# A change to a kernel

A Trainium2 kernel in raw Bass for eight cores. Each change is traced through the code before it is run; then its result is given, and at the end why.

## The inputs

From the reference program:

~~~python
kernel_name = 'mk_prb_d1_jaxref_2048_3d7a72'
def setup_inputs(seed: int = 0):
    np.random.seed(seed)
    _w = jnp.asarray
    def _L0_attn_setup():
        import jax, jax.numpy as jnp
        import numpy as np
        EMBED_DIM = 2048
        NUM_HEADS = 16
        HEAD_DIM = EMBED_DIM // NUM_HEADS
        SCALE = HEAD_DIM ** (-0.5)
        NEG = -9000000000000000.0
        def _act_quant(x):
            s = 127.0 / jnp.clip(jnp.max(jnp.abs(x), axis=-1, keepdims=True), 1e-05)
            return jnp.clip(jnp.round(x * s), -128.0, 127.0) / s
        def _weight_quant(w):
            s = 1.0 / jnp.clip(jnp.mean(jnp.abs(w)), 1e-05)
            return jnp.clip(jnp.round(w * s), -1.0, 1.0) / s
        def _bitlinear(x, w):
            xq = x + jax.lax.stop_gradient(_act_quant(x) - x)
            wq = w + jax.lax.stop_gradient(_weight_quant(w) - w)
            return jnp.einsum('bnc,oc->bno', xq, wq)
        key = jax.random.key(seed)
        k1, k2, k3 = jax.random.split(key, 3)
        x = jax.random.normal(k1, (2, 2048, EMBED_DIM), dtype=jnp.float32)
        w_qkv = jax.random.normal(k2, (3 * EMBED_DIM, EMBED_DIM), dtype=jnp.float32) * EMBED_DIM ** (-0.5)
        w_proj = jax.random.normal(k3, (EMBED_DIM, EMBED_DIM), dtype=jnp.float32) * EMBED_DIM ** (-0.5)
        return {'x': x, 'w_qkv': w_qkv, 'w_proj': w_proj}
    _L0_attn_in = _L0_attn_setup()
    def _L0_ffn_setup():
        import jax, jax.numpy as jnp
        import numpy as np
        EPS_LN = 1e-05
        EPS_ACT = 1e-05
        EPS_W = 1e-08
        def _layer_norm(x):
            mu = jnp.mean(x, axis=-1, keepdims=True)
            xc = x - mu
            var = jnp.mean(xc * xc, axis=-1, keepdims=True)
            return xc * jax.lax.rsqrt(var + EPS_LN)
        def _activation_quant(x):
            scale = 127.0 / jnp.clip(jnp.max(jnp.abs(x), axis=-1, keepdims=True), EPS_ACT)
            return jnp.clip(jnp.round(x * scale), -128, 127) / scale
        def _weight_quant(w):
            scale = jnp.clip(jnp.mean(jnp.abs(w)), EPS_W)
            return jnp.clip(jnp.round(w / scale), -1, 1) * scale
        def _bitlinear(x, w, b):
            xn = _layer_norm(x)
            xq = _activation_quant(xn)
            wq = _weight_quant(w)
            return jnp.einsum('bsd,fd->bsf', xq, wq) + b
        key = jax.random.key(seed)
        k1, k2, k3, k4, k5 = jax.random.split(key, 5)
        d_model, d_ff = (2048, 8192)
        B, S = (4, 2048)
        x = jax.random.normal(k1, (B, S, d_model), dtype=jnp.float32)
        lim1 = 1.0 / np.sqrt(d_model)
        lim2 = 1.0 / np.sqrt(d_ff)
        w1 = jax.random.uniform(k2, (d_ff, d_model), jnp.float32, -lim1, lim1)
        b1 = jax.random.uniform(k3, (d_ff,), jnp.float32, -lim1, lim1)
        w2 = jax.random.uniform(k4, (d_model, d_ff), jnp.float32, -lim2, lim2)
        b2 = jax.random.uniform(k5, (d_model,), jnp.float32, -lim2, lim2)
        return {'x': x, 'w1': w1, 'b1': b1, 'w2': w2, 'b2': b2}
    _L0_ffn_in = _L0_ffn_setup()
    _d = {
        "L0_attn_x": _L0_attn_in["x"],
        "L0_attn_w_qkv": _L0_attn_in["w_qkv"],
        "L0_attn_w_proj": _L0_attn_in["w_proj"],
        "L0_ffn_w1": _L0_ffn_in["w1"],
        "L0_ffn_b1": _L0_ffn_in["b1"],
        "L0_ffn_w2": _L0_ffn_in["w2"],
        "L0_ffn_b2": _L0_ffn_in["b2"],
    }
    _x0 = _d["L0_attn_x"]
    _d["L0_attn_x"] = jax.random.normal(jax.random.fold_in(jax.random.key(seed), 1), (4, 2048, 2048), dtype=_x0.dtype)
    del _x0
    return _d
~~~

## The kernel

This version passes the check below. Parts that the changes do not touch are left out, as marked.

~~~python
import contextlib
import numpy as np
import ml_dtypes
import concourse.bass as bass
import concourse.mybir as mybir
from concourse.bass_utils import run_bass_kernel_spmd
F32 = mybir.dt.float32
BF16 = mybir.dt.bfloat16
I32 = mybir.dt.int32
AF = mybir.ActivationFunctionType
ALU = mybir.AluOpType
AX = mybir.AxisListType.X
P = 128
C = 2048
F = 8192
# ... lines 16 to 18 left out
CC = C // P
FC = F // P
NT = NOWN // P
NP = 8
NG = 8
# ... lines 24 to 31 left out
NSLOT = NG * 16
NA = 48
N1 = 64
NPJ = 16
N2 = 64
LASTUNIT = (3, 5, 9, 11, 19, 19)
class Sig:
    def __init__(self, nc, name, before, book):
        self.sem = nc.alloc_semaphore(name)
        self.n = 0
        self.before = before.get(name, {}) if before else None
        self.named = book.setdefault(name, {})
    def up(self, key=None, by=1):
        self.n += by
        if key is not None:
            self.named[key] = self.n
        return by
    def at(self, key):
        return 1 if self.before is None else self.before[key]
class Ring:
# ... lines 52 to 54 left out
    def sem(self, k):
        return self.sems[k % self.n]
    def full(self, k):
        return 16 * (k // self.n + 1)
def nblk(i):
    return 2 * i + 2
def slot_of(sg):
    g, s = divmod(sg, 16)
    return g, s // 8, ORDER[s % 8]
def fillers(s):
    return range(20 * s // 16, 20 * (s + 1) // 16)
def chunks(u):
    return range(32 * (u - 4) // 28, 32 * (u - 3) // 28) if u >= 4 else range(0)
# ... lines 68 to 73 stand in the diff
    x_all = nc.dram_tensor("x_all", [TALL, C], F32, kind="ExternalInput")
    wa = nc.dram_tensor("wa", [NA, P, 2048], F32, kind="ExternalInput")
    wp = nc.dram_tensor("wp", [NPJ, P, 2048], F32, kind="ExternalInput")
    w1 = nc.dram_tensor("w1", [N1, P, 2048], F32, kind="ExternalInput")
    w2 = nc.dram_tensor("w2", [N2, P, 2048], F32, kind="ExternalInput")
    b1 = nc.dram_tensor("b1", [P, F], F32, kind="ExternalInput")
    b2 = nc.dram_tensor("b2", [P, C], F32, kind="ExternalInput")
# ... lines 81 to 83 left out
    out = nc.dram_tensor("out", [NOWN, C], F32, kind="ExternalOutput")
    xf_d = nc.dram_tensor("xf_d", [NT, P, C], BF16, kind="Internal")
    o_d = nc.dram_tensor("o_d", [NOWN, C], BF16, kind="Internal")
    h_d = nc.dram_tensor("h_d", [NOWN, F], BF16, kind="Internal")
# ... lines 88 to 100 left out
    ones = const("ones", P, F32, 4)
# ... lines 102 to 115 left out
    wsc = const("wsc", 24, F32, 4)
    qs = const("qs", 8, F32, 4)
    dqv = const("dqv", 16, F32, 4)
    dq1 = const("dq1", 8, F32, 4)
    dqp = const("dqp", 8, F32, 4)
# ... lines 121 to 126 left out
    hsum = const("hsum", 128, F32, 4)
    hsq = const("hsq", 128, F32, 4)
# ... lines 129 to 131 left out
    def at(name, cols, dt, kb):
        return nc.alloc_sbuf_tensor_at(name, [P, cols], dt, offset=MAP + int(kb * KB))
    xqT = at("xqT", CC * TALL, BF16, 0)
# ... lines 135 to 146 left out
    xs = [at(f"xs{i}", C, F32, xkb[i]) for i in range(8)]
    xqb = [at(f"xqb{i}", C, BF16, 104 + 4 * i) for i in range(2)]
    yf = at("yf", C, F32, 112)
# ... lines 150 to 162 stand in the diff
    ar = [at(f"ar{i}", 512, F32, 176 + 2 * i) for i in range(4)]
    qb = [at(f"qb{i}", 2048, BF16, 184 + 4 * i) for i in range(2)]
# ... lines 165 to 174 stand in the diff
        xT = [st.enter_context(nc.psum_tensor(f"xT{i}", [P, 1024], BF16)) for i in range(6)]
    with contextlib.ExitStack() as st:
        st.enter_context(nc.psum_tensor("xT_again", [P, 3072], F32))
        bcp = st.enter_context(nc.psum_tensor("bcp", [P, 512], F32))
        scp = st.enter_context(nc.psum_tensor("scp", [P, 512], F32))
    with contextlib.ExitStack() as st:
# ... lines 181 to 183 left out
        ac = [st.enter_context(nc.psum_tensor(f"ac{i}", [P, 512], F32)) for i in range(2)]
    with contextlib.ExitStack() as st:
        bk = [st.enter_context(nc.psum_tensor(f"bk{i}", [P, 512], F32)) for i in range(8)]
    with contextlib.ExitStack() as st:
        st.enter_context(nc.psum_tensor("bk_again", [P, 2048], F32))
# ... lines 189 to 195 left out
    ld_xf = ring("ld_xf", 8)
    st_o = ring("st_o", 2)
    ld_b1 = ring("ld_b1", 2)
    ld_b2 = ring("ld_b2", 2)
    ld_o = ring("ld_o", 2)
    st_h = ring("st_h", 4)
# ... lines 202 to 209 left out
    v_small = sig("v_small")
# ... lines 211 to 213 left out
    v_tern = sig("v_tern")
# ... lines 215 to 217 left out
    v_z = sig("v_z")
    v_run = sig("v_run")
    v_qp = sig("v_qp")
    v_hq = sig("v_hq")
    v_acc = sig("v_acc")
    v_out = sig("v_out")
    a_sum = sig("a_sum")
# ... lines 225 to 227 left out
    a_o = sig("a_o")
    a_h = sig("a_h")
    a_sq = sig("a_sq")
# ... lines 231 to 237 left out
    p_sc = sig("p_sc")
    p_u = sig("p_u")
# ... lines 240 to 242 left out
    p_f = sig("p_f")
# ... lines 244 to 257 left out
    def piece_dst(n, lo, hi):
        if n < NA:
            return wq[n % 6][:, lo:hi]
        if n < NA + N1 + NPJ:
            f, k = divmod(n - NA, 4)
            return wr[f % 2][:, k * 2048 + lo:k * 2048 + hi]
        return w2q[(n - NA - N1 - NPJ) % 4][:, lo:hi]
    with nc.Block() as block:
        @block.sync
        def _(s):
# ... lines 268 to 270 left out
            for n in range(NA):
                if n == 0:
                    s.wait_ge(ld_x.sem(3), ld_x.full(3))
                if n >= 5:
                    s.wait_ge(a_sum.sem, a_sum.at(n - 5))
                dst = (ws + ss)[n % 5]
                s.dma_start(out=dst[:, :], in_=wa[n, :, :]).then_inc(ld_sum.sem(n), 16)
            def load_piece(n):
                if n < 3:
                    s.wait_ge(a_sum.sem, a_sum.at(45 + n))
                else:
                    s.wait_ge(v_tern.sem, v_tern.at((n - 3, 1)))
# ... lines 283 to 295 stand in the diff
            for b in range(2 * NT):
                s.wait_ge(st_hq.sem(b), st_hq.full(b))
                s.dma_start(out=hqT[2 + b // NT][b % NT][:, :], in_=hq_d[b, :, :]).then_inc(ld_hq.sem(b), 16)
                if b % 4 == 3:
                    load_piece(NA + 84 + b // 4)
            for n in range(NA + 88, NA + N1 + NPJ + N2):
                load_piece(n)
        @block.gpsimd
        def _(g):
# ... lines 305 to 317 left out
            def store_o(gr):
                g.wait_ge(a_o.sem, a_o.at(16 * gr + 15))
                g.dma_start(out=bass.AP(o_d, gr * 256, [[C, P], [P * C, NT], [1, 256]]),
                            in_=os_[gr % 2][:, :]).then_inc(st_o.sem(gr), 16)
            for n in range(N1 + NPJ + N2):
                if n < 2:
                    g.wait_ge(a_sum.sem, a_sum.at(43 + n))
# ... lines 325 to 333 stand in the diff
                g.dma_start(out=b1s[f % 2][:, :], in_=b1[:, f * 512:(f + 1) * 512]).then_inc(ld_b1.sem(f), 16)
# ... lines 335 to 348 stand in the diff
                g.wait_ge(a_h.sem, a_h.at(u))
                g.dma_start(out=h_d[t * P:(t + 1) * P, f * 512:(f + 1) * 512],
                            in_=hr[u % 4][:, :]).then_inc(st_h.sem(u), 16)
            g.wait_ge(a_sq.sem, a_sq.at(127))
# ... lines 353 to 355 left out
            def store_acc(u):
                g.wait_ge(v_acc.sem, v_acc.at(u))
                g.dma_start(out=acc_d[u, :, :], in_=ar[u % 4][:, :]).then_inc(st_acc.sem(u), 16)
# ... lines 359 to 366 left out
            def load_xr(k):
                o, t = divmod(k, NT)
# ... lines 369 to 376 left out
            def load_acc(k):
                if k >= 8:
                    g.wait_ge(st_out.sem(k - 8), st_out.full(k - 8))
                g.dma_start(out=ao[k % 8][:, :], in_=acc_d[k, :, :]).then_inc(ld_acc.sem(k), 16)
            def add_x(k):
                o = k // NT
                g.wait_ge(ld_xr.sem(k), ld_xr.full(k))
                g.wait_ge(ld_b2.sem(o), ld_b2.full(o))
                g.tensor_tensor(xr[k % 4][:, :], xr[k % 4][:, :], b2s[o % 2][:, :],
                                ALU.add).then_inc(g_xs.sem, g_xs.up(k))
                g.wait_ge(ld_acc.sem(k), ld_acc.full(k))
# ... lines 388 to 390 left out
            g.wait_ge(p_f.sem, p_f.at((19, 7)))
            for k in range(28, 32):
                g.wait_ge(st_acc.sem(k), st_acc.full(k))
            for b in range(14, 16):
                g.wait_ge(st_hq.sem(b), st_hq.full(b))
# ... lines 396 to 419 left out
            for t in range(NT):
                g.wait_ge(st_out.sem(24 + t), st_out.full(24 + t))
        @block.vector
        def _(v):
            def tern_half(n, h):
                lo, hi = h * 1024, (h + 1) * 1024
                if n < NA:
                    col = 0
                    if h == 0 and n >= 6:
                        v.wait_ge(p_u.sem, p_u.at((n // 6 - 1, LASTUNIT[n % 6])))
# ... lines 430 to 436 stand in the diff
                else:
                    col = 3
                    m = n - NA - N1 - NPJ
                    if h == 0 and m < 4:
                        v.wait_ge(p_f.sem, p_f.at((18, 7)))
                    elif h == 0 and m % 16 == 3:
                        v.wait_ge(p_f2.sem, p_f2.at(m // 16 * NT - 1))
                    elif h == 0:
                        v.wait_ge(p_w2.sem, p_w2.at(m - 4))
                if h == 0:
                    v.wait_ge(ld_w.sem(n), ld_w.full(n))
                near = wi[n % 3][:, lo:hi]
                v.tensor_scalar(near, ws[n % 3][:, lo:hi], wsc[:, 4 + col:5 + col], 1.0, ALU.mult,
                                ALU.min).then_inc(v_tern.sem, v_tern.up())
                v.wait_ge(v_tern.sem, v_tern.n)
                v.tensor_scalar(piece_dst(n, lo, hi), near, -1.0, None,
                                ALU.max).then_inc(v_tern.sem, v_tern.up((n, h)))
            def wscale_sum(col, lo, hi):
                v.wait_ge(a_sum.sem, a_sum.at(hi - 1))
                v.reduce_sum(wsc[:, 12 + col:13 + col], cs[:, lo:hi],
                             axis=AX).then_inc(v_small.sem, v_small.up(("wsum", col)))
            def wscale_fin(col, src, count, eps):
                v.wait_ge(p_sc.sem, p_sc.at(col))
                v.tensor_scalar(wsc[:, col:col + 1], src, 1.0 / count, eps, ALU.mult,
                                ALU.max).then_inc(v_small.sem, v_small.up())
                v.wait_ge(v_small.sem, v_small.n)
                v.reciprocal(wsc[:, 4 + col:5 + col], wsc[:, col:col + 1]).then_inc(
                    v_small.sem, v_small.up(("wsc", col)))
                v.wait_ge(v_small.sem, v_small.n)
            v.memset(kc[:, 0:1], MAGIC).then_inc(v_small.sem, v_small.up())
            v.memset(kc[:, 1:2], LNEPS).then_inc(v_small.sem, v_small.up("kc"))
            v.memset(ones[:, :], 1.0).then_inc(v_small.sem, v_small.up("ones"))
            def x_stats(p):
                for j in range(2):
                    t = 2 * p + j
                    v.wait_ge(ld_x.sem(t), ld_x.full(t))
# ... lines 473 to 568 left out
            v.tensor_tensor(wsc[:, 16:17], wsc[:, 0:1], wsc[:, 0:1], ALU.mult).then_inc(v_small.sem, v_small.up())
            v.wait_ge(v_small.sem, v_small.n)
            v.tensor_scalar(qs[:, 0:8], amq[:, 0:24:3], wsc[:, 16:17], SCALE, ALU.mult,
                            ALU.mult).then_inc(v_small.sem, v_small.up())
            v.tensor_scalar(dqv[:, 0:16:2], amq[:, 0:24:3], wsc[:, 0:1], None,
                            ALU.mult).then_inc(v_small.sem, v_small.up())
            v.tensor_scalar(dqv[:, 1:16:2], amq[:, 1:24:3], wsc[:, 0:1], None,
                            ALU.mult).then_inc(v_small.sem, v_small.up("dqv"))
            def k_evac(gr, j):
                hd, ch = (0, j) if j < 4 else (1, j - 6)
                v.wait_ge(p_u.sem, p_u.at((gr, j)))
                v.tensor_tensor(kT[2 * (gr % 2) + hd][:, ch * 512:(ch + 1) * 512], ac[(20 * gr + j) % 2][:, :],
                                bck[:, ch * 512:(ch + 1) * 512], ALU.mult).then_inc(v_k.sem, v_k.up((gr, j)))
            v.wait_ge(v_bck.sem, v_bck.n)
            v.wait_ge(v_small.sem, v_small.n)
            for n, evacs in ((0, ()), (1, (0, 1)), (2, (2, 3)), (3, (6, 7)), (4, (8, 9)), (5, ()), (6, ()),
                             (7, ()), (8, ()), (9, ())):
                tern_half(n, 0)
                tern_half(n, 1)
                for j in evacs:
                    k_evac(0, j)
            def pT_copy(sg, b):
                gr, hd, i = slot_of(sg)
                nb_ = min(8, nblk(i) - 8 * b) * P
                v.wait_ge(p_t.sem, p_t.at((sg, b)))
                if b == 0 and sg >= 2:
# ... lines 595 to 600 stand in the diff
                    pT_copy(sg - 2, 1)
                if sg < NSLOT:
                    gr, hd, i = slot_of(sg)
                    if sg == 80:
                        wscale_sum(1, NA, NA + N1)
# ... lines 606 to 611 stand in the diff
                    v.tensor_reduce(mx[:, sg % 2:sg % 2 + 1], sp_[:, 0:nblk(i) * P], op=ALU.max, axis=AX,
                                    negate=True).then_inc(v_nb.sem, v_nb.up())
                    v.wait_ge(v_nb.sem, v_nb.n)
                    v.tensor_tensor(nb[:, sg % 2:sg % 2 + 1], mx[:, sg % 2:sg % 2 + 1], qs[:, i:i + 1],
                                    ALU.mult).then_inc(v_nb.sem, v_nb.up(sg))
                if 1 <= sg <= NSLOT:
                    pT_copy(sg - 1, 0)
                    v.wait_ge(a_exp.sem, a_exp.at(sg - 1))
                    if sg >= 5:
                        v.wait_ge(a_o.sem, a_o.at(sg - 5))
                    v.reciprocal(rinv[:, (sg - 1) % 4:(sg - 1) % 4 + 1],
                                 rsum[:, (sg - 1) % 4:(sg - 1) % 4 + 1]).then_inc(v_nb.sem, v_nb.up(("ri", sg - 1)))
                if g < 7:
# ... lines 625 to 661 stand in the diff
                                apply_absolute_value=True).then_inc(v_small.sem, v_small.up())
                v.wait_ge(v_small.sem, v_small.n)
                v.tensor_scalar(qst[:, 8 + q:9 + q], qst[:, q:q + 1], ACTEPS, 1.0 / 127.0, ALU.max,
                                ALU.mult).then_inc(v_small.sem, v_small.up())
                v.wait_ge(v_small.sem, v_small.n)
                v.reciprocal(qst[:, 16 + q:17 + q], qst[:, 8 + q:9 + q]).then_inc(
                    v_small.sem, v_small.up(("qp", q)))
            def qp_quant(q):
                v.wait_ge(a_qy.sem, a_qy.at(q))
                if q >= 2:
# ... lines 672 to 688 stand in the diff
            v.tensor_reduce(hst[:, 0:8], bass.AP(rmx, 0, [[NT * 512, P], [512, NT], [1, 512]]), op=ALU.max,
                            axis=AX).then_inc(v_small.sem, v_small.up())
            v.tensor_reduce(hst[:, 8:16], bass.AP(rmn, 0, [[NT * 512, P], [512, NT], [1, 512]]), op=ALU.min,
                            axis=AX).then_inc(v_small.sem, v_small.up())
            v.wait_ge(a_sq.sem, a_sq.at(127))
            v.tensor_reduce(hst[:, 16:24], bass.AP(hsum, 0, [[128, P], [16, NT], [1, 16]]), op=ALU.add,
                            axis=AX).then_inc(v_small.sem, v_small.up())
            v.tensor_reduce(hst[:, 24:32], bass.AP(hsq, 0, [[128, P], [16, NT], [1, 16]]), op=ALU.add,
                            axis=AX).then_inc(v_small.sem, v_small.up())
            v.wait_ge(v_small.sem, v_small.n)
            v.tensor_scalar(hst[:, 16:24], hst[:, 16:24], 1.0 / F, None, ALU.mult).then_inc(
                v_small.sem, v_small.up())
            v.wait_ge(v_small.sem, v_small.n)
            v.tensor_tensor(hst[:, 32:40], hst[:, 16:24], hst[:, 16:24], ALU.mult).then_inc(
                v_small.sem, v_small.up())
            v.wait_ge(v_small.sem, v_small.n)
            v.scalar_tensor_tensor(hst[:, 40:48], hst[:, 24:32], 1.0 / F, hst[:, 32:40], ALU.mult,
# ... lines 706 to 719 left out
            v.tensor_tensor(hst[:, 96:104], hst[:, 80:88], hst[:, 88:96], ALU.mult).then_inc(
                v_small.sem, v_small.up())
            v.wait_ge(v_small.sem, v_small.n)
            v.tensor_scalar(hst[:, 104:112], hst[:, 96:104], ACTEPS, 1.0 / 127.0, ALU.max, ALU.mult).then_inc(
# ... lines 724 to 727 left out
            v.tensor_tensor(hst[:, 112:120], hst[:, 0:8], hst[:, 88:96], ALU.mult).then_inc(
                v_small.sem, v_small.up())
            v.wait_ge(v_small.sem, v_small.n)
            v.scalar_tensor_tensor(hst[:, 120:128], hst[:, 16:24], -1.0, hst[:, 112:120], ALU.mult,
                                   ALU.mult).then_inc(v_small.sem, v_small.up("hab"))
            v.tensor_scalar(dq2[:, 0:8], hst[:, 104:112], wsc[:, 3:4], None, ALU.mult).then_inc(
                v_small.sem, v_small.up("dq2"))
            v.tensor_scalar(dqp[:, 0:8], qst[:, 8:16], wsc[:, 2:3], None, ALU.mult).then_inc(
                v_small.sem, v_small.up("dqp"))
            v.wait_ge(v_small.sem, v_small.n)
            def hq_quant(c):
# ... lines 739 to 741 left out
                v.tensor_scalar(qq[c % 2][:, :], qy[c % 2][:, :], MAGIC, MAGIC, ALU.add,
                                ALU.subtract).then_inc(v_hq.sem, v_hq.up(c))
            def acc_evac(u):
                o, t = divmod(u, NT)
# ... lines 746 to 752 stand in the diff
                for c in chunks(u):
                    hq_quant(c)
                tern_half(NA + 4 * (17 + o) + t // 2, t % 2)
# ... lines 756 to 758 left out
            def out_evac(o):
                for t in range(NT):
# ... lines 761 to 763 left out
                    v.scalar_tensor_tensor(ao[t][:, :], bk[t][:, :], dq2[:, t:t + 1], ao[t][:, :],
                                           ALU.mult, ALU.add).then_inc(v_out.sem, v_out.up(k))
            for m in range(4, N2):
                if m >= 16 and m % 16 == 3:
                    out_evac(m // 16 - 1)
                tern_half(NA + N1 + NPJ + m, 0)
                tern_half(NA + N1 + NPJ + m, 1)
            out_evac(3)
        @block.scalar
        def _(a):
            def piece_sum(n, buf, sem, full):
                a.wait_ge(sem, full)
                a.activation(buf[:, :], buf[:, :], AF.Abs,
                             accum_out=cs[:, n:n + 1]).then_inc(a_sum.sem, a_sum.up(n))
            def sum_a(n):
                piece_sum(n, (ws + ss)[n % 5], ld_sum.sem(n), ld_sum.full(n))
            def sum_b(n):
                piece_sum(NA + n, ss[n % 2], ld_sum2.sem(n), ld_sum2.full(n))
            def x_center(p):
                a.wait_ge(v_small.sem, v_small.at(("xst", p)))
                a.activation(sds[:, 3 * p:3 * p + 2], mv[:, 4 * p + 1:4 * p + 4:2], AF.Sqrt, bias=kc[:, 1:2],
                             scale=1.0).then_inc(a_x.sem, a_x.up())
                a.activation(sds[:, 3 * p + 2:3 * p + 3], ve[:, 3 * p + 2:3 * p + 3], AF.Sqrt, bias=kc[:, 1:2],
                             scale=1.0).then_inc(a_x.sem, a_x.up())
                for j in range(2):
                    t = 2 * p + j
                    a.activation(xs[t % 8][:, :], xs[t % 8][:, :], AF.Identity, bias=nm[:, t:t + 1],
                                 scale=1.0).then_inc(a_x.sem, a_x.up(("xc", t)))
            def x_scaled(p):
# ... lines 793 to 795 left out
                a.activation(yf[:, :], xs[2 * p % 8][:, :], AF.Identity, bias=kc[:, 0:1],
                             scale=ya[:, 3 * p + 2:3 * p + 3]).then_inc(a_x.sem, a_x.up(("yf", p)))
                a.wait_ge(a_x.sem, a_x.n)
                for j in range(2):
                    t = 2 * p + j
                    a.activation(xs[t % 8][:, :], xs[t % 8][:, :], AF.Identity, bias=kc[:, 0:1],
                                 scale=ya[:, 3 * p + j:3 * p + j + 1]).then_inc(a_x.sem, a_x.up(("y", t)))
# ... lines 803 to 813 left out
            for n in range(4 * NP, NA):
                sum_a(n)
            def qv_evac(gr, j):
                u = 20 * gr + j
                a.wait_ge(p_u.sem, p_u.at((gr, j)))
                if j < 12:
                    hd, ch = (0, j - 4) if j < 6 else (1, j - 10)
                    a.activation(qT[2 * (gr % 2) + hd][:, ch * 512:(ch + 1) * 512], ac[u % 2][:, :], AF.Copy,
                                 scale=1.0).then_inc(a_qv.sem, a_qv.up((gr, j)))
                else:
                    for e in range(2):
                        t = 2 * (j - 12) + e
                        a.activation(vv[gr % 2][:, t * 256:(t + 1) * 256], ac[u % 2][:, e * 256:(e + 1) * 256],
                                     AF.Copy, scale=dqv[:, t:t + 1]).then_inc(a_qv.sem, a_qv.up((gr, j)))
            a.wait_ge(v_small.sem, v_small.at("dqv"))
            for n, j in enumerate((4, 5, 10, 11, 12, 13, 14, 15, 16, 17, 18, 19)):
# ... lines 830 to 835 stand in the diff
                    gr, hd, i = slot_of(sg)
                    a.wait_ge(v_nb.sem, v_nb.at(sg))
# ... lines 838 to 841 left out
                    a.activation(pr[sg % 2][:, 0:nblk(i) * P], sp_[:, 0:nblk(i) * P], AF.Exp,
                                 bias=nb[:, sg % 2:sg % 2 + 1], scale=qs[:, i:i + 1],
                                 accum_out=rsum[:, sg % 4:sg % 4 + 1]).then_inc(a_exp.sem, a_exp.up(sg))
                if sg >= 2:
# ... lines 846 to 848 left out
                    a.wait_ge(v_nb.sem, v_nb.at(("ri", so)))
                    if so % 16 == 0 and gr >= 2:
# ... lines 851 to 892 stand in the diff
            def load_h(c):
                q, t = part_of(c)
# ... lines 895 to 900 left out
            def h_scaled(c):
# ... lines 902 to 907 left out
                else:
                    a.wait_ge(ld_h.sem(c // 2), ld_h.full(c // 2))
                    src = ql[c // 2 % 2]
                a.activation(qy[c % 2][:, :], src[:, :], AF.Identity, bias=hst[:, 120 + t:121 + t],
                             scale=hst[:, 112 + t:113 + t]).then_inc(a_hy.sem, a_hy.up(c))
            for q in range(4):
                a.wait_ge(st_h.sem(124 + q), st_h.full(124 + q))
# ... lines 915 to 918 left out
            a.activation(hst[:, 56:64], hst[:, 48:56], AF.Sqrt, bias=kc[:, 1:2], scale=1.0).then_inc(
# ... lines 920 to 923 left out
            for c in range(32):
# ... lines 925 to 932 left out
                for hh in range(2):
                    a.wait_ge(p_hT.sem, p_hT.at((c, hh)))
                    dst = hqT[q][t] if q < 2 else qb[c // 2 % 2]
                    a.activation(dst[:, hh * 1024:(hh + 1) * 1024], bt[2 * (c % 2) + hh][:, :], AF.Copy,
                                 scale=1.0).then_inc(a_hT.sem, a_hT.up((c, hh)))
# ... lines 938 to 940 left out
        def _(te):
            te.wait_ge(ld_const.sem, ld_const.at("all"))
            te.wait_ge(v_small.sem, v_small.at("ones"))
# ... lines 944 to 966 left out
            te.wait_ge(v_small.sem, v_small.at(("wsum", 0)))
# ... lines 968 to 971 left out
            def acc_free(u):
                gr, j = divmod(u, 20)
                if j < 4 or 6 <= j < 10:
                    te.wait_ge(v_k.sem, v_k.at((gr, j)))
                else:
                    te.wait_ge(a_qv.sem, a_qv.at((gr, j)))
            def unit(gr, j):
                u = 20 * gr + j
                acc = ac[u % 2]
# ... lines 981 to 1037 left out
            def attn_v(sg):
# ... lines 1039 to 1043 left out
                if sg >= 1:
                    te.wait_ge(a_o.sem, a_o.at(sg - 1))
                for q in range(n):
                    m = te.matmul(op[:, 0:P], pT[sg % 2][:, q * P:(q + 1) * P],
# ... lines 1048 to 1053 stand in the diff
                    acc_free(118)
                    te.wait_ge(v_small.sem, v_small.at(("wsum", 1)))
# ... lines 1056 to 1061 stand in the diff
                    probs_t(sg - 1, 0)
                if sg >= 2:
                    attn_v(sg - 2)
# ... lines 1065 to 1081 stand in the diff
                    te.wait_ge(a_xp.sem, a_xp.at((q - 1, 1)))
                for hh in range(2):
                    for e in range(8):
                        m = te.transpose(bt[2 + hh][:, e * P:(e + 1) * P],
                                         qq[q % 2][:, (8 * hh + e) * P:(8 * hh + e + 1) * P], idb[:, :])
                    m.then_inc(p_xp.sem, p_xp.up((q, hh)))
            def hq_t(c):
                te.wait_ge(v_hq.sem, v_hq.at(c))
# ... lines 1090 to 1096 stand in the diff
                    for e in range(8):
# ... lines 1098 to 1123 stand in the diff
                    te.wait_ge(a_xp.sem, a_xp.at((t, 1)))
# ... lines 1125 to 1131 stand in the diff
                for c in chunks(u):
                    hq_t(c)
            for o in range(4):
                for k in range(16):
                    n = 16 * o + k
                    te.wait_ge(v_tern.sem, v_tern.at((NA + N1 + NPJ + n, 1)))
                    for e in range(4):
                        fc = 4 * k + e
                        q = fc // 16
# ... lines 1141 to 1147 stand in the diff
                                te.wait_ge(v_out.sem, v_out.at((o - 1) * NT + t))
                            if o == 0 and q >= 2 and fc % 16 == 0:
                                te.wait_ge(ld_hq.sem((q - 2) * NT + t), 16)
                            m = te.matmul(bk[t][:, :], hqT[q][t][:, (fc % 16) * P:(fc % 16 + 1) * P],
                                          w2q[n % 4][:, e * 512:(e + 1) * 512],
# ... lines 1153 to 1155 left out
                            elif e == 3 and t == NT - 1:
# ... lines 1157 to 1165 left out
def stage_inputs(x, wqkv, wproj, w1v, b1v, w2v, b2v):
    idb = np.eye(P).astype(ml_dtypes.bfloat16)
    idf = np.eye(P).astype(np.float32)
    kp = pieces_of(wqkv[C:2 * C], P, C)
    qp = pieces_of(wqkv[0:C], P, C)
# ... lines 1171 to 1212 left out
~~~

## The check

Each version is built for the chip and then run in the instruction-level simulator with its race detector on. The run must end, and the outputs must be finite and agree with the reference within bounds. A version can fail by a data race, a semaphore race, a deadlock, NaN or inf, wrong values, a read of memory that it has not written, or a refusal by the build. The simulator fills memory that was never written with NaN and refuses most reads of bytes that still belong to an earlier tile. The race detector takes semaphore waits and drains, with what follows from them, as order. Queue order serves between TensorE's matmuls and transposes, except in the row-tile case below; on another engine it does not order a compute instruction's write after an earlier compute instruction's read, whatever the distance. It also counts as data races, when nothing orders them, two engines on one PSUM bank and 32-partition quadrant, reads included; two matmuls from different row tiles of one tiling mode into one bank and quadrant; and two Pool instructions in which different Q7 cores both read or both write the same 16 partitions, the cores being counted from each operand's start partition. A wait on an engine's compute instruction covers its earlier compute instructions. Most reads of SBUF or PSUM bytes last written under another tensor's name are refused, padding included.

## Change 1, to the kernel above

~~~diff
--- before.py
+++ after.py
@@ -68,6 +68,11 @@
 def part_of(c):
     b, even = c // 2, c % 2 == 0
     return (b // NT if even else 2 + b // NT), b % NT
+def early(s):
+    return range(16 * (s - 2) // 14, 16 * (s - 1) // 14) if s >= 2 else range(0)
+def early_gelu(s):
+    return range(early(s).start // 2 * 2 - 2, early(s).start // 2 * 2) if (
+        s >= 3 and early(s).start // 2 > early(s - 1).start // 2) else range(0)
 def build_once(before):
     book = {}
     nc = bass.Bass("TRN2", target_bir_lowering=False)
@@ -150,13 +155,13 @@
     xq1 = at("xq1", C, BF16, 144)
     xq1T = at("xq1T", C, BF16, 148)
     xf = [at(f"xf{t}", C, BF16, 4 * t) for t in range(NT)]
-    wr = [at(f"wr{i}", CC * 512, BF16, 32 + 16 * i) for i in range(2)]
+    wr = [at(f"wr{i}", CC * 512, BF16, (128, 48)[i]) for i in range(2)]
     ql = [at(f"ql{i}", C, BF16, 64 + 4 * i) for i in range(2)]
     qy = [at(f"qy{i}", C, F32, 72 + 8 * i) for i in range(2)]
     qq = [at(f"qq{i}", C, BF16, 88 + 4 * i) for i in range(2)]
     xp = [at(f"xp{t}", C, BF16, 96 + 4 * t) for t in range(NT)]
-    rmx = at("rmx", NT * 512, BF16, 128)
-    rmn = at("rmn", NT * 512, BF16, 136)
+    rmx = at("rmx", NT * 512, BF16, 32)
+    rmn = at("rmn", NT * 512, BF16, 40)
     hr = [at(f"hr{i}", 512, BF16, 144 + i) for i in range(4)]
     b1s = [at(f"b1s{i}", 512, F32, 148 + 2 * i) for i in range(2)]
     zz = [at(f"zz{i}", 512, F32, 176 + 2 * i) for i in range(8)]
@@ -165,10 +170,10 @@
     xr = [at(f"xr{i}", 512, F32, 48 + 2 * i) for i in range(4)]
     b2s = [at(f"b2s{i}", 512, F32, 56 + 2 * i) for i in range(2)]
     ao = [at(f"ao{i}", 512, F32, 176 + 2 * i) for i in range(8)]
-    w2q = [at(f"w2q{i}", 2048, BF16, 32 + 4 * i) for i in range(4)]
+    w2q = [at(f"w2q{i}", 2048, BF16, 128 + 4 * i) for i in range(4)]
     def hq_at(q, t):
         if q == 1:
-            return 128 + 4 * t if t < 6 else 192 + 4 * (t - 6)
+            return (32, 36, 40, 44, 144, 148, 192, 196)[t]
         return (0, 0, 64, 96)[q] + 4 * t
     hqT = [[at(f"hqT{q}_{t}", 2048, BF16, hq_at(q, t)) for t in range(NT)] for q in range(4)]
     with contextlib.ExitStack() as st:
@@ -283,13 +288,13 @@
                 s.dma_start(out=ws[n % 3][:, :], in_=piece_src(n)).then_inc(ld_w.sem(n), 16)
             for n in range(NA):
                 load_piece(n)
-            for n in range(NA, NA + 3):
+            for n in range(NA, NA + 7):
                 load_piece(n)
             s.wait_ge(p_u.sem, p_u.at((7, 19)))
             s.wait_ge(st_xf.sem(7), st_xf.full(7))
             for t in range(NT):
                 s.dma_start(out=xf[t][:, :], in_=xf_d[t, :, :]).then_inc(ld_xf.sem(t), 16)
-            for n in range(NA + 3, NA + 84):
+            for n in range(NA + 7, NA + 84):
                 load_piece(n)
             s.wait_ge(p_f.sem, p_f.at((19, 7)))
             s.wait_ge(a_hT.sem, a_hT.at((31, 1)))
@@ -325,9 +330,8 @@
                 else:
                     g.wait_ge(a_sum.sem, a_sum.at(NA + n - 2))
                 g.dma_start(out=ss[n % 2][:, :], in_=piece_src(NA + n)).then_inc(ld_sum2.sem(n), 16)
-                if n >= 34 and (n - 34) % 16 == 0:
-                    store_o((n - 34) // 16)
-            store_o(7)
+                if n in (32, 52, 71, 90, 109, 128):
+                    store_o((n - 32) // 19)
             def load_b1(f):
                 if f >= 2:
                     g.wait_ge(v_z.sem, v_z.at((f - 2, 7)))
@@ -335,14 +339,17 @@
             g.wait_ge(p_u.sem, p_u.at((7, 19)))
             load_b1(0)
             load_b1(1)
-            for q in range(2):
-                g.wait_ge(st_o.sem(6 + q), st_o.full(6 + q))
+            store_o(6)
             for u in range(16 * NT):
                 f, t = divmod(u, NT)
                 if t == 1 and 1 <= f < 15:
                     load_b1(f + 1)
-                if t == 0 and 1 <= f <= 8:
-                    q = f - 1
+                if u == early_gelu(15).stop:
+                    store_o(7)
+                    for q in range(2):
+                        g.wait_ge(st_o.sem(6 + q), st_o.full(6 + q))
+                if t == 0 and 3 <= f <= 10:
+                    q = f - 3
                     if q >= 2:
                         g.wait_ge(a_qy.sem, a_qy.at(q - 2))
                     g.dma_start(out=ql[q % 2][:, :], in_=o_d[q * P:(q + 1) * P, :]).then_inc(ld_o.sem(q), 16)
@@ -430,7 +437,9 @@
                 elif n < NA + N1 + NPJ:
                     col = 1 if n < NA + N1 else 2
                     f = (n - NA) // 4
-                    if h == 0 and f < 2:
+                    if f == 0 and h == 0:
+                        v.wait_ge(p_u.sem, p_u.at((7, LASTUNIT[n - NA])))
+                    elif h == 0 and f < 2:
                         v.wait_ge(p_u.sem, p_u.at((7, 19)))
                     elif h == 0:
                         v.wait_ge(p_f.sem, p_f.at((f - 2, 7)))
@@ -595,6 +604,28 @@
                     v.wait_ge(p_o.sem, p_o.at(sg - 2))
                 v.tensor_copy(pT[sg % 2][:, b * 1024:b * 1024 + nb_], tp[:, 0:nb_]).then_inc(
                     v_pT.sem, v_pT.up((sg, b)))
+            def z_evac(u):
+                f, t = divmod(u, NT)
+                v.wait_ge(p_f.sem, p_f.at((f, t)))
+                v.wait_ge(ld_b1.sem(f), ld_b1.full(f))
+                if u >= 8:
+                    v.wait_ge(a_sq.sem, a_sq.at(u - 8))
+                else:
+                    v.wait_ge(a_sum.sem, a_sum.at(191))
+                v.scalar_tensor_tensor(zz[u % 8][:, :], (ac[u % 2] if u < 16 else bk[(u - 16) % 6])[:, :], dq1[:, t:t + 1], b1s[f % 2][:, :],
+                                       ALU.mult, ALU.add).then_inc(v_z.sem, v_z.up((f, t)))
+            def run_ext(u):
+                f, t = divmod(u, NT)
+                v.wait_ge(a_h.sem, a_h.at(u))
+                tm = rmx[:, t * 512:(t + 1) * 512]
+                tn = rmn[:, t * 512:(t + 1) * 512]
+                if f == 0:
+                    v.tensor_copy(tm, hr[u % 4][:, :]).then_inc(v_run.sem, v_run.up())
+                    v.tensor_copy(tn, hr[u % 4][:, :]).then_inc(v_run.sem, v_run.up(u))
+                else:
+                    v.wait_ge(v_run.sem, v_run.at(u - 8))
+                    v.tensor_tensor(tm, tm, hr[u % 4][:, :], ALU.max).then_inc(v_run.sem, v_run.up())
+                    v.tensor_tensor(tn, tn, hr[u % 4][:, :], ALU.min).then_inc(v_run.sem, v_run.up(u))
             for sg in range(NSLOT + 2):
                 g, s = divmod(sg, 16)
                 if sg >= 2 and nblk(slot_of(sg - 2)[2]) > 8:
@@ -606,6 +637,11 @@
                         wscale_fin(1, ac[0][:, 0:1], float(C * F), 1.0e-8)
                         v.tensor_scalar(dq1[:, 0:8], amq[:, 2:24:3], wsc[:, 1:2], None,
                                         ALU.mult).then_inc(v_small.sem, v_small.up("dq1"))
+                    if sg == 112:
+                        wscale_sum(2, NA + N1, NA + N1 + NPJ)
+                        wscale_sum(3, NA + N1 + NPJ, 192)
+                        wscale_fin(2, ac[0][:, 0:1], float(C * C), 1.0e-5)
+                        wscale_fin(3, ac[1][:, 0:1], float(C * F), 1.0e-8)
                     v.wait_ge(p_s.sem, p_s.at(sg))
                     if sg >= 2:
                         v.wait_ge(a_exp.sem, a_exp.at(sg - 2))
@@ -625,37 +661,21 @@
                     if s % 4 != 3:
                         k = s - s // 4
                         n = 10 + 6 * g + k // 2
-                        if n < NA:
+                        if n < NA + 4:
                             tern_half(n, k % 2)
                     for j in fillers(s):
                         if j < 4 or 6 <= j < 10:
                             k_evac(g + 1, j)
                 elif sg < NSLOT:
-                    tern_half(NA + s // 2, s % 2)
-            wscale_sum(2, NA + N1, NA + N1 + NPJ)
-            wscale_sum(3, NA + N1 + NPJ, 192)
-            wscale_fin(2, ac[0][:, 0:1], float(C * C), 1.0e-5)
-            wscale_fin(3, ac[1][:, 0:1], float(C * F), 1.0e-8)
-            def z_evac(u):
-                f, t = divmod(u, NT)
-                v.wait_ge(p_f.sem, p_f.at((f, t)))
-                v.wait_ge(ld_b1.sem(f), ld_b1.full(f))
-                if u >= 8:
-                    v.wait_ge(a_sq.sem, a_sq.at(u - 8))
-                v.scalar_tensor_tensor(zz[u % 8][:, :], bk[u % 6][:, :], dq1[:, t:t + 1], b1s[f % 2][:, :],
-                                       ALU.mult, ALU.add).then_inc(v_z.sem, v_z.up((f, t)))
-            def run_ext(u):
-                f, t = divmod(u, NT)
-                v.wait_ge(a_h.sem, a_h.at(u))
-                tm = rmx[:, t * 512:(t + 1) * 512]
-                tn = rmn[:, t * 512:(t + 1) * 512]
-                if f == 0:
-                    v.tensor_copy(tm, hr[u % 4][:, :]).then_inc(v_run.sem, v_run.up())
-                    v.tensor_copy(tn, hr[u % 4][:, :]).then_inc(v_run.sem, v_run.up(u))
-                else:
-                    v.wait_ge(v_run.sem, v_run.at(u - 8))
-                    v.tensor_tensor(tm, tm, hr[u % 4][:, :], ALU.max).then_inc(v_run.sem, v_run.up())
-                    v.tensor_tensor(tn, tn, hr[u % 4][:, :], ALU.min).then_inc(v_run.sem, v_run.up(u))
+                    if s < 4:
+                        tern_half(NA + 4 + s, 0)
+                        tern_half(NA + 4 + s, 1)
+                    for u in early(s):
+                        z_evac(u)
+                    if s >= 8:
+                        tern_half(NA + 8 + (s - 8) // 2, s % 2)
+                    for u in early_gelu(s - 1):
+                        run_ext(u)
             def qp_scale(q):
                 v.wait_ge(ld_o.sem(q), ld_o.full(q))
                 v.tensor_reduce(qst[:, q:q + 1], ql[q % 2][:, :], op=ALU.max, axis=AX,
@@ -672,17 +692,17 @@
                     v.wait_ge(p_xp.sem, p_xp.at((q - 2, 1)))
                 v.tensor_scalar(qq[q % 2][:, :], qy[q % 2][:, :], MAGIC, None,
                                 ALU.subtract).then_inc(v_qp.sem, v_qp.up(q))
-            for u in range(16 * NT):
+            for u in range(early_gelu(13).stop, 14):
+                run_ext(u)
+            for u in range(16, 16 * NT):
                 f, t = divmod(u, NT)
-                if 1 <= f:
-                    tern_half(NA + 4 * (f + 1) + t // 2, t % 2)
-                if 1 <= f <= 8 and t == 1:
-                    qp_scale(f - 1)
-                if 1 <= f <= 8 and t == 5:
-                    qp_quant(f - 1)
+                tern_half(NA + 4 * (f + 1) + t // 2, t % 2)
+                if 3 <= f <= 10 and t == 1:
+                    qp_scale(f - 3)
+                if 3 <= f <= 10 and t == 5:
+                    qp_quant(f - 3)
                 z_evac(u)
-                if u >= 2:
-                    run_ext(u - 2)
+                run_ext(u - 2)
             run_ext(126)
             run_ext(127)
             v.wait_ge(v_run.sem, v_run.n)
@@ -746,7 +766,7 @@
                 v.wait_ge(p_f.sem, p_f.at((16 + o, t)))
                 if u >= 4:
                     v.wait_ge(st_acc.sem(u - 4), st_acc.full(u - 4))
-                v.tensor_scalar(ar[u % 4][:, :], bk[(u + 2) % 4][:, :], dqp[:, t:t + 1], None,
+                v.tensor_scalar(ar[u % 4][:, :], bk[u % 4][:, :], dqp[:, t:t + 1], None,
                                 ALU.mult).then_inc(v_acc.sem, v_acc.up(u))
             for u in range(32):
                 o, t = divmod(u, NT)
@@ -830,6 +850,20 @@
                 qv_evac(0, j)
                 if n < 10:
                     sum_b(n)
+            def gelu(u):
+                f, t = divmod(u, NT)
+                a.wait_ge(v_z.sem, v_z.at((f, t)))
+                if u >= 4:
+                    a.wait_ge(st_h.sem(u - 4), st_h.full(u - 4))
+                    a.wait_ge(v_run.sem, v_run.at(u - 4))
+                    a.wait_ge(a_sq.sem, a_sq.at(u - 4))
+                a.activation(hr[u % 4][:, :], zz[u % 8][:, :], AF.Gelu, bias=0.0, scale=1.0,
+                             accum_out=hsum[:, t * 16 + f:t * 16 + f + 1]).then_inc(a_h.sem, a_h.up(u))
+            def square(u):
+                f, t = divmod(u, NT)
+                a.wait_ge(a_h.sem, a_h.at(u))
+                a.activation(zz[u % 8][:, :], hr[u % 4][:, :], AF.Square, bias=0.0, scale=1.0,
+                             accum_out=hsq[:, t * 16 + f:t * 16 + f + 1]).then_inc(a_sq.sem, a_sq.up(u))
             for sg in range(NSLOT + 2):
                 g, s = divmod(sg, 16)
                 if sg < NSLOT:
@@ -851,42 +885,32 @@
                         a.wait_ge(st_o.sem(gr - 2), st_o.full(gr - 2))
                     a.activation(os_[gr % 2][:, i * 256 + hd * P:i * 256 + hd * P + P], op[:, 0:P], AF.Copy,
                                  scale=rinv[:, so % 4:so % 4 + 1]).then_inc(a_o.sem, a_o.up(so))
-                if sg < NSLOT:
-                    for n in range(10 + 134 * sg // 128, 10 + 134 * (sg + 1) // 128):
+                if sg < 112:
+                    for n in range(10 + 134 * sg // 112, 10 + 134 * (sg + 1) // 112):
                         sum_b(n)
                 if g < 7:
                     for j in fillers(s):
                         if 4 <= j < 6 or j >= 10:
                             qv_evac(g + 1, j)
-            def gelu(u):
-                f, t = divmod(u, NT)
-                a.wait_ge(v_z.sem, v_z.at((f, t)))
-                if u >= 4:
-                    a.wait_ge(st_h.sem(u - 4), st_h.full(u - 4))
-                    a.wait_ge(v_run.sem, v_run.at(u - 4))
-                    a.wait_ge(a_sq.sem, a_sq.at(u - 4))
-                a.activation(hr[u % 4][:, :], zz[u % 8][:, :], AF.Gelu, bias=0.0, scale=1.0,
-                             accum_out=hsum[:, t * 16 + f:t * 16 + f + 1]).then_inc(a_h.sem, a_h.up(u))
-            def square(u):
-                f, t = divmod(u, NT)
-                a.wait_ge(a_h.sem, a_h.at(u))
-                a.activation(zz[u % 8][:, :], hr[u % 4][:, :], AF.Square, bias=0.0, scale=1.0,
-                             accum_out=hsq[:, t * 16 + f:t * 16 + f + 1]).then_inc(a_sq.sem, a_sq.up(u))
+                elif sg < NSLOT:
+                    for u in early_gelu(s):
+                        gelu(u)
+                        square(u)
             def qp_scaled(q):
                 a.wait_ge(v_small.sem, v_small.at(("qp", q)))
                 if q >= 2:
                     a.wait_ge(v_qp.sem, v_qp.at(q - 2))
                 a.activation(qy[q % 2][:, :], ql[q % 2][:, :], AF.Identity, bias=kc[:, 0:1],
                              scale=qst[:, 16 + q:17 + q]).then_inc(a_qy.sem, a_qy.up(q))
-            for u in range(16 * NT):
+            for u in range(early_gelu(15).stop, 16 * NT):
                 f, t = divmod(u, NT)
                 gelu(u)
                 square(u)
-                if 1 <= f <= 8 and t == 2:
-                    qp_scaled(f - 1)
-                if 2 <= f <= 9 and t == 0:
+                if 3 <= f <= 10 and t == 2:
+                    qp_scaled(f - 3)
+                if 4 <= f <= 11 and t == 0:
                     for hh in range(2):
-                        q = f - 2
+                        q = f - 4
                         a.wait_ge(p_xp.sem, p_xp.at((q, hh)))
                         a.activation(xp[q][:, hh * 1024:(hh + 1) * 1024], bt[2 + hh][:, :], AF.Copy,
                                      scale=1.0).then_inc(a_xp.sem, a_xp.up((q, hh)))
@@ -1048,6 +1072,27 @@
                                   vv[gr % 2][:, q * 256 + hd * P:q * 256 + hd * P + P],
                                   start=(q == 0), stop=(q == n - 1))
                 m.then_inc(p_o.sem, p_o.up(sg))
+            def ffn_unit(u):
+                f, t = divmod(u, NT)
+                if u < 2:
+                    te.wait_ge(v_small.sem, v_small.at(("wsc", 3)))
+                elif u < 16:
+                    te.wait_ge(v_z.sem, v_z.at(divmod(u - 2, NT)))
+                elif u < 22:
+                    if u == 21:
+                        te.wait_ge(a_o.sem, a_o.at(NSLOT - 1))
+                else:
+                    te.wait_ge(v_z.sem, v_z.at(divmod(u - 6, NT)))
+                if f == 0:
+                    te.wait_ge(ld_xf.sem(t), ld_xf.full(t))
+                acc = ac[u % 2] if u < 16 else bk[(u - 16) % 6]
+                for cc in range(CC):
+                    if t == 0 and cc % 4 == 0:
+                        te.wait_ge(v_tern.sem, v_tern.at((NA + 4 * f + cc // 4, 1)))
+                    m = te.matmul(acc[:, :], xf[t][:, cc * P:(cc + 1) * P],
+                                  wr[f % 2][:, cc * 512:(cc + 1) * 512],
+                                  start=(cc == 0), stop=(cc == CC - 1))
+                m.then_inc(p_f.sem, p_f.up((f, t)))
             for sg in range(NSLOT + 2):
                 g, s = divmod(sg, 16)
                 if sg == 80:
@@ -1056,6 +1101,14 @@
                     te.matmul(ac[0][:, 0:1], ones[:, :], wsc[:, 13:14], start=True, stop=True).then_inc(
                         p_sc.sem, p_sc.up(1))
                     te.wait_ge(v_small.sem, v_small.at(("wsc", 1)))
+                if sg == 112:
+                    acc_free(158)
+                    acc_free(159)
+                    te.wait_ge(v_small.sem, v_small.at(("wsum", 3)))
+                    te.matmul(ac[0][:, 0:1], ones[:, :], wsc[:, 14:15], start=True, stop=True).then_inc(
+                        p_sc.sem, p_sc.up(2))
+                    te.matmul(ac[1][:, 0:1], ones[:, :], wsc[:, 15:16], start=True, stop=True).then_inc(
+                        p_sc.sem, p_sc.up(3))
                 if sg < NSLOT:
                     scores(sg)
                 if 1 <= sg <= NSLOT:
@@ -1065,17 +1118,11 @@
                 if g < 7:
                     for j in fillers(s):
                         unit(g + 1, j)
+                elif sg < NSLOT:
+                    for u in early(s):
+                        ffn_unit(u)
                 if 1 <= sg <= NSLOT and nblk(slot_of(sg - 1)[2]) > 8:
                     probs_t(sg - 1, 1)
-            acc_free(158)
-            acc_free(159)
-            te.wait_ge(v_small.sem, v_small.at(("wsum", 3)))
-            te.matmul(ac[0][:, 0:1], ones[:, :], wsc[:, 14:15], start=True, stop=True).then_inc(
-                p_sc.sem, p_sc.up(2))
-            te.matmul(ac[1][:, 0:1], ones[:, :], wsc[:, 15:16], start=True, stop=True).then_inc(
-                p_sc.sem, p_sc.up(3))
-            te.wait_ge(a_o.sem, a_o.at(NSLOT - 1))
-            te.wait_ge(v_small.sem, v_small.at(("wsc", 3)))
             def xp_t(q):
                 te.wait_ge(v_qp.sem, v_qp.at(q))
                 if q >= 1:
@@ -1090,7 +1137,7 @@
                 if c >= 2:
                     te.wait_ge(a_hT.sem, a_hT.at((c - 2, 1)))
                 elif c == 0:
-                    te.wait_ge(v_z.sem, v_z.at((15, 5)))
+                    te.wait_ge(v_z.sem, v_z.at((15, 3)))
                 else:
                     te.wait_ge(a_xp.sem, a_xp.at((7, 1)))
                 for hh in range(2):
@@ -1098,26 +1145,15 @@
                         m = te.transpose(bt[2 * (c % 2) + hh][:, e * P:(e + 1) * P],
                                          qq[c % 2][:, (8 * hh + e) * P:(8 * hh + e + 1) * P], idb[:, :])
                     m.then_inc(p_hT.sem, p_hT.up((c, hh)))
-            for f in range(16):
-                for t in range(NT):
-                    u = f * NT + t
-                    if u >= 6:
-                        te.wait_ge(v_z.sem, v_z.at(divmod(u - 6, NT)))
-                    if f == 0:
-                        te.wait_ge(ld_xf.sem(t), ld_xf.full(t))
-                    for cc in range(CC):
-                        if t == 0 and cc % 4 == 0:
-                            te.wait_ge(v_tern.sem, v_tern.at((NA + 4 * f + cc // 4, 1)))
-                        m = te.matmul(bk[u % 6][:, :], xf[t][:, cc * P:(cc + 1) * P],
-                                      wr[f % 2][:, cc * 512:(cc + 1) * 512],
-                                      start=(cc == 0), stop=(cc == CC - 1))
-                    m.then_inc(p_f.sem, p_f.up((f, t)))
-                    if 1 <= f <= 8 and t == 7:
-                        xp_t(f - 1)
+            for u in range(16, 16 * NT):
+                f, t = divmod(u, NT)
+                ffn_unit(u)
+                if 3 <= f <= 10 and t == 7:
+                    xp_t(f - 3)
             for u in range(4 * NT):
                 o, t = divmod(u, NT)
                 if u < 4:
-                    te.wait_ge(v_z.sem, v_z.at((15, (2, 3, 6, 7)[u])))
+                    te.wait_ge(v_z.sem, v_z.at((15, 4 + u)))
                 else:
                     te.wait_ge(v_acc.sem, v_acc.at(u - 4))
                 if o == 0:
@@ -1125,7 +1161,7 @@
                 for cc in range(CC):
                     if t == 0 and cc % 4 == 0:
                         te.wait_ge(v_tern.sem, v_tern.at((NA + 4 * (16 + o) + cc // 4, 1)))
-                    m = te.matmul(bk[(u + 2) % 4][:, :], xp[t][:, cc * P:(cc + 1) * P],
+                    m = te.matmul(bk[u % 4][:, :], xp[t][:, cc * P:(cc + 1) * P],
                                   wr[o % 2][:, cc * 512:(cc + 1) * 512],
                                   start=(cc == 0), stop=(cc == CC - 1))
                 m.then_inc(p_f.sem, p_f.up((16 + o, t)))
@@ -1141,7 +1177,7 @@
                         for t in range(NT):
                             if fc == 0 and o == 0:
                                 if t < 4:
-                                    te.wait_ge(v_acc.sem, v_acc.at((30, 31, 28, 29)[t]))
+                                    te.wait_ge(v_acc.sem, v_acc.at(28 + t))
                                 else:
                                     te.wait_ge(a_hT.sem, a_hT.at((30 + (t - 4) // 2, t % 2)))
                             elif fc == 0:
~~~

### Trace

1. Hunks in order.
- `early`, `early_gelu`: new schedules.
- Map: `wr[0]` to 128, `rmx`/`rmn` to 32 and 40, `w2q` to 128, `hqT[1]` to 32–44, 144, 148, 192, 196.
- sync: seven FFN pieces before `p_u.at((7, 19))`.
- gpsimd: `store_o` at new n; `store_o(6)` and `store_o(7)` later; `ql` loads shifted by two f.
- vector: `tern_half` waits `LASTUNIT`; `z_evac`/`run_ext` moved into group 7; scales 2 and 3 at sg 112.
- `acc_evac`: bank `u % 4`.
- scalar: `gelu`/`square` in group 7; `sum_b` finished by sg 111.
- TensorE: `ffn_unit` in group 7 on `ac`, then `bk[(u-16) % 6]`; new waits for banks.

2. Schedules by hand. `early` gives s=2:{0}, 3:{1}, 4:{2}, 5:{3}, 6:{4}, 7:{5}, 8:{6,7}, 9:{8}, …, 14:{13}, 15:{14,15}: all 16 units once. `early_gelu` gives 4:{0,1}, 6:{2,3}, 8:{4,5}, 9:{6,7}, 11:{8,9}, 13:{10,11}, 15:{12,13}; `early_gelu(15).stop` is 14 and `early_gelu(13).stop` is 12. Vector runs `run_ext` one slot later, 0–11 in the loop, then 12–13, then `u - 2` from 14. Every u appears once, and scalar resumes at 14.

3. Can gpsimd block scalar through `store_o`? The stores at n=32, 52, 71, 90, 109, 128 have gr 0–5. Scalar reaches `a_o(16gr+15)` at sg 16gr+17, after sums below `10+134*(16gr+17)//112`: 30, 49, 68, 87, 106, 126. The loads issued by then end at 32, 52, 71, 90, 109, 128, so each need is met. In reverse, scalar waits for `st_o(gr-2)` at sg 34, 50, …, 114. The last needs n=128, whose load waits for sum 126, done at sg 97. No cycle. `store_o(6)` needs sg 113; `store_o(7)` at u=14 needs sg 129, while gelu 0–13 need only slots to 127.

4. Scales at sg 112. Sums end at `10+134*112//112` = 144, so `a_sum.at(191)` is reached in scalar's sg 111. TensorE waits `acc_free(158)`, `acc_free(159)` and `("wsum", 3)`, writes `ac[0]` and `ac[1]`, and vector reads them. `ffn_unit(0)` and `(1)` wait `("wsc", 3)`, so the banks are free. `dq1` dates from sg 80. Closed.

5. Pieces into `wr[0]`. In g=6, `n = 46 + k//2` reaches 48 at k=4 (s=5), 49 at s=8, 50 at s=10, 51 at s=13. Waits are `p_u((7,3))`, `(7,5)`, `(7,9)`, `(7,11)`; TensorE issues those at s=3, 4, 7, 9, so no cycle. Does byte 128+4k belong to `wq[k]`? The allocation of `wq` is left out. The passing code retires `wq[n % 6]` by the same `LASTUNIT` entry, and 48..51 continue n%6 = 0..3, which is consistent. Pieces 52–55 go to `wr[1]` at 48–64, over `xqT` (0–64), after `p_u((7,19))`.

6. Loads of pieces. n=54 waits `v_tern((51,1))` at s=14 of group 6, then sync waits `p_u((7,19))`, at sg 111, and loads `xf`. n=55 follows `v_tern((52,1))` and is wanted at s=3. Piece 56 (f=2, `wr[0]`) waits `p_f((0,7))`; at s=8 vector has done `z_evac(7)` just before, so the count is there. After the loop u=16 starts at piece 60 and f=15 ends at 115. No gap: s=8..15 cover 56–59.

7. Cycle among engines in group 7? TensorE at s does scores, probabilities, attention, then FFN. `ffn_unit(7)` at s=8 waits `v_z(5)`, from s=7; unit 15 at s=15 waits `v_z(13)`, from s=14. `z_evac(8)` at s=9 waits `a_sq(0)`, scalar s=4; `z_evac(15)` waits `a_sq(7)`, scalar s=9. `gelu(4)` at s=8 waits `v_run(0)` (s=5) and `st_h(0)`; `gelu(12)` at s=15 waits `v_run(8)`, at vector's s=12. `run_ext(0)` at s=5 waits `a_h(0)`, scalar s=4. Each edge goes to an earlier slot or to an instruction earlier in the slot. `load_b1(2)` at u=9 needs `v_z((0,7))`, ready.

8. SBUF under early FFN. `zz` at 176–192: for u<8 the line `v.wait_ge(a_sum.sem, a_sum.at(191))` closes the last sums, whose `ss` buffers appear to lie there (their addresses are left out); from u=8 `a_sq(u-8)` serves. `hr` (144) and `b1s` (148) follow `p_u((7,19))`, directly or through `p_f`. `rmx`/`rmn` at 32–48 lie on `xqT`, dead after that same wait. `xf` loads wait it too. `ql` at 64 waits for `st_o` 6 and 7, which imply all `a_o`, hence all attention reads.

9. PSUM. u<16 alternates `ac` and waits `v_z(u-2)`. Units 16–21 take `bk[0..5]` with only u=21 waiting on `a_o(127)`. Are banks 0–4 free at u=16? Lines 181–183 are left out; `sp_` holds 2048 fp32 columns, four banks, leaving one each for `tp` and `op`, and two for `ac`. Probabilities of slot 127 imply `a_exp(127)`, hence that vector's reduction is over; `attn_v(127)` needs the `pT` copies, hence the `tp` reads. `op` is last read by the scalar copy, which the u=21 wait covers if `op` is bank 5. If the order were `op` before `tp`, u=20 would collide, a condition the printed lines do not settle; the placement of the wait agrees with bank 5. The Trainium skill's page on PSUM says two engines on one bank and quadrant collide even on reads, so this is the tight point.

10. Tail banks. Units 122 and 123 map to `(106 % 6, 107 % 6)` = 4, 5, covered by `v_z((15,3))` for `hq_t(0)`. Units 124–127 map to 0–3, covered by `v_z((15, 4+u))`. Acc u uses `u % 4` in both writer and reader; 28–31 land on 0–3, matching `v_acc.at(28 + t)`. `xp_t(0)` at u=31 uses banks 6 and 7, last `ac` units 14 and 15; `ffn_unit(31)` waits `v_z(25)`, later than both.

11. Projection shift. For q: load at f=q+3, t=0; scale t=1; scalar t=2; quant t=5; transpose t=7; evacuation at f=q+4, t=0. q=7 ends at f=11, before `a_xp.at((7,1))`. Consistent on all queues.

12. Late map. `w2q` at 128 covers `wr[0]`, last read by `(18,7)`, which m<4 waits for. `hqT[1]` at 32–44 covers `rmx`/`rmn`, reduced before `hst` feeds scalar; 144 and 148 hold `hr` and `b1s` as in the former map. `xr`/`b2s` at 48–60 over `wr[1]` wait `p_f((19,7))`. Closed.

13. Forecast: counts, banks and waits agree, and no fault appears. The riskiest new access is TensorE on the old attention banks at u=16–21, closed by the probability and `pT` waits and `te.wait_ge(a_o.sem, a_o.at(NSLOT - 1))`. Remaining doubt rests on hidden allocations.

Verdict before the run: it passes the check (chance of passing: 84 in 100).

### Result

The version passed the check. It also gave the right result on a Trainium2 chip.

## Why change 1 passed

A near version deadlocked:

~~~text
DeadlockException: Deadlock detected!
simulate(): machine quiescent with 5 timeline(s) still parked — deadlock:
  Core 0: DVE waits for ACT, ACT waits for DVE.
  Core 0: DVE is stuck at I-4531 (EventSemaphore, just before kernel.py:623): a_h (Sem219) is 4 and must be >= 5. ACT I-8676 (Activation, kernel.py:860) would add 1, but comes 2 instructions after I-8674, where ACT is stuck; 123 more instructions would add to it.
  Core 0: ACT is stuck at I-8674 (EventSemaphore, just before kernel.py:860): v_run (Sem209) is 8 and must be >= 26. DVE I-4532 (TensorCopy, kernel.py:623) would add 1, but comes 1 instruction after I-4531, where DVE is stuck; 271 more instructions would add to it.
[cut]
~~~

From that version to this one:

~~~diff
--- before.py
+++ after.py
@@ -693,5 +693,5 @@
                 v.tensor_scalar(qq[q % 2][:, :], qy[q % 2][:, :], MAGIC, None,
                                 ALU.subtract).then_inc(v_qp.sem, v_qp.up(q))
-            for u in range(early_gelu(14).stop, 14):
+            for u in range(early_gelu(13).stop, 14):
                 run_ext(u)
             for u in range(16, 16 * NT):
~~~

The place that the near version broke is the hand-over of `run_ext` from the group 7 loop to the code after it. Vector runs `early_gelu(s - 1)` in slot s, so the loop covers units 0 to 11. `early_gelu(13)` is `range(10, 12)`, and `for u in range(early_gelu(13).stop, 14)` adds exactly 12 and 13. Each unit is then named once in `v_run`.

`early_gelu(14)` is `range(0)`, because `early(14).start // 2` and `early(13).start // 2` are both 6. Its stop is 0, so the near version issued units 0 to 13 after the loop, 0 to 11 of them for the second time. `self.named[key] = self.n` keeps the last count of a key. The loop makes 24 increments, and the repeated `run_ext(0)` makes two more, so `v_run.at(0)` becomes 26.

`gelu(4)` waits on `v_run.at(u - 4)`, hence the message's "v_run (Sem209) is 8 and must be >= 26". Eight is units 0 to 3 done. Vector then stands in `run_ext(4)`, whose `a_h.at(4)` is 5 while `a_h` is 4. In this version `v_run.at(0)` is 2, met in slot 5, before `gelu(4)` in slot 8. The rule comes from the code's `Sig` class; the message confirms its numbers. The version also gave the right result on the chip.

The trace in hindsight. The forecast was right. Step 2 decided it: it expanded both schedules, found `early_gelu(13).stop` is 12, and showed that "Every u appears once". Step 7 then put `v_run(0)` at slot 5 ahead of `gelu(4)` at slot 8, the very pair on which the near version stopped. The trace did not say that a repeated key would raise the count that earlier waits read. Steps 5, 8 and 9 leaned on left-out allocations: the address of `wq`, that of `ss`, and the order of `op` and `tp`. Step 10 assumed which banks `bt` holds. The pass settles these for the simulator's checker, and the chip run adds a right result.

To carry over. When a loop is split into an early part and a remainder, evaluate the helper that gives the remainder's start at that very argument, an empty range included. With a key table that keeps the last count, a unit issued twice raises the value for which earlier waits stand.
